# A change to a kernel

A Trainium2 kernel in raw Bass. Each change is traced through the code before it is run; then its result is given, and at the end why.

## The inputs

From the reference program:

~~~python
kernel_name = 'mk_xattn_ffn_d2_seqx_r4_2a03cb'
~~~

The reference program's inputs, by name, type and shape:

~~~text
x: float32 [4, 512, 512]
ctx_2048: float32 [4, 1024, 512]
mask_BxS2_bk0: bool [4, 1024]
L0_xattn_decay: float32 []
L0_xattn_W_in: float32 [512, 512]
L0_xattn_b_in: float32 [512]
L0_xattn_W_out: float32 [512, 512]
L0_xattn_b_out: float32 [512]
L0_xattn_gamma: float32 [512]
L0_xattn_beta: float32 [512]
L0_ffn_SU_ug: float32 [512]
L0_ffn_SU_dp: float32 [2048]
L0_ffn_Wscale_ug: float32 [4096]
L0_ffn_Wscale_dp: float32 [512]
L0_ffn_W_up: float32 [2048, 512]
L0_ffn_W_gate: float32 [2048, 512]
L0_ffn_W_down: float32 [512, 2048]
L1_ffn_gate_kernel: float32 [512, 32]
L1_ffn_gate_proj: float32 [32, 512, 192]
L1_ffn_up_proj: float32 [32, 512, 192]
L1_ffn_down_proj: float32 [32, 192, 512]
~~~

## The kernel

This version passes the check below. Parts that the changes do not touch are left out, as marked.

~~~python
from contextlib import ExitStack
import numpy as np
import concourse.bass as bass
from concourse import mybir
F32 = mybir.dt.float32
F16 = mybir.dt.float16
U8 = mybir.dt.uint8
I32 = mybir.dt.int32
ALU = mybir.AluOpType
ACT = mybir.ActivationFunctionType
AXX = mybir.AxisListType.X
P = 128
B, S, D, T2 = 4, 512, 512, 1024
KC = D // P
TT = S // P
NT = B * TT
INTER = 2048
FC = INTER // P
NE, M, TOPK = 32, 192, 8
# ... lines 20 to 25 left out
NTOK = B * S
NTILE = NTOK * TOPK // P + NE
TABLE = NTILE + 8
LIST = NTOK // P
TW = D + NE
U = 8
AHEAD = U // 2
V = 4
NEWTON = 13
MAGIC = 0x5F3759DF
KEYC = T2 // P
# ... lines 37 to 39 left out
N_S = 32.0
H_S = 64.0
C_S = 64.0
P_S = 1024.0
E_S = 64.0
C_BIN, C_SUG, C_SDP, C_WU, C_WG, C_DEC = 0, KC, 2 * KC, 2 * KC + FC, 2 * KC + 2 * FC, 2 * KC + 3 * FC
# ... lines 46 to 51 stand in the diff
    at = 3 * slot + place
# ... lines 53 to 65 stand in the diff
    return None, None, None
def wait(eng, sem, value):
    if isinstance(value, int) and value <= 0:
        return
    eng.wait_ge(sem, value)
# ... lines 71 to 73 left out
def build(nc, a_x, a_ctxT, a_ctx, a_mask, a_winT, a_woutT, a_cols, a_rows, a_wug, a_wdT,
          a_gk, a_exp, a_ident, a_had, a_tri, d_exp, d_list, d_tok, a_out):
    ctx = ExitStack()
    with ctx:
        def sb(name, shape, dt):
            return ctx.enter_context(nc.sbuf_tensor(name, shape, dt))
        def sem(name):
            return ctx.enter_context(nc.semaphore(name))
        X = sb("X", [P, NT * D], F32)
        HT = sb("HT", [P, 8192], F32)
        Z = sb("Z", [P, TT, D], F32)
        SUMM = sb("SUMM", [P, B, D], F32)
        ROWS = sb("ROWS", [P, 4, D], F32)
        COLS = sb("COLS", [P, NCOL], F32)
        BIG = sb("BIG", [P, 24576], F32)
        EX = sb("EX", [P, 3072], F32)
        ident = sb("ident", [P, P], F32)
        had = sb("had", [P, 2, P], F16)
        st = sb("st", [P, TT, 6], F32)
        mv = sb("mv", [P, TT, 2], F32)
        sm = sb("sm", [P, 16], F32)
        SG = sb("SG", [P, 2, FC], F32)
        cm = sb("cm", [P, KC, B], F32)
        sT = sb("sT", [P, KC, B], F32)
        valid = sb("valid", [P, B], F32)
        attn = sb("attn", [P, 2, 6], F32)
        nw = sb("nw", [P, 4, TT], F32)
        gk = sb("gk", [P, KC, NE], F32)
        gkh = sb("gkh", [P, KC, NE], F16)
        gkl = sb("gkl", [P, KC, NE], F16)
        tri = sb("tri", [P, 4, P], F16)
        RT = sb("RT", [P, 4, TT, NE], F32)
        G = sb("G", [P, 2, TT, NE], F32)
        SEL = sb("SEL", [P, TT, NE], F16)
        SELS = sb("SELS", [P, NE], F16)
        M8 = sb("M8", [P, TT, 8], F32)
        RS = sb("RS", [P, 2, TT], F32)
        RI = sb("RI", [P, 3, TT * NE], I32)
        RP = sb("RP", [P, TT * NE], F32)
        EOFF = sb("EOFF", [P, TT, NE], F32)
# ... lines 114 to 119 stand in the diff
            v = t[:, start:start + n].bitcast(F16)
            if len(shape) == 2:
                return v.rearrange("p (a b) -> p a b", a=shape[0])
            return v
        def f32(t, start, shape):
            v = t[:, start:start + int(np.prod(shape))]
            if len(shape) == 2:
                return v.rearrange("p (a b) -> p a b", a=shape[0])
            return v
        cxT = [f32(BIG, i * 4096, (KC, T2)) for i in range(B)]
        winT = f32(BIG, 16384, (KC, D))
        woutT = f32(BIG, 18432, (KC, D))
        vrow = BIG[:, 20480:20480 + T2]
        ones = BIG[:, 21504:21504 + T2]
        junk = BIG[:, 22528:22528 + T2]
        ssum = EX[0:B, 2048:2048 + D]
        WA = [f32(X, TT * D, (FC, P)), f32(X, 2 * TT * D, (FC, P)), f32(HT, 2048, (FC, P))]
        WB = f32(X, 3 * TT * D, (FC, P))
        Sh = f16(EX, 0, (FC, P))
        Sl = f16(EX, 1024, (FC, P))
        wug = f16(BIG, 0, (FC // 2, 2 * KC * 512))
        wst = [f32(HT, 4096, (KC, 512)), f32(HT, 6144, (KC, 512))]
        wst += [f32(BIG, 8192 + i * 2048, (KC, 512)) for i in range(4)] + wst
        w2h = f16(BIG, 16384, (FC, D))
        w2l = f16(BIG, 20480, (FC, D))
# ... lines 145 to 149 left out
        Z16 = Z[:, :, :].bitcast(F16)
        uh = [Z16[:, :, k * 2 * P:k * 2 * P + P] for k in range(KC)]
        ul = [Z16[:, :, k * 2 * P + P:(k + 1) * 2 * P] for k in range(KC)]
        gs = [EX[:, i * 512:(i + 1) * 512] for i in range(2)]
        af = [EX[:, 1024 + i * 512:1536 + i * 512] for i in range(2)]
        ah = [f16(EX, 2048 + i * 256, (512,)) for i in range(2)]
        al = [f16(EX, 2560 + i * 256, (512,)) for i in range(2)]
        cTst = f32(HT, 4096, (KC, T2))
        cTh = [f16(BIG, i * 8192, (KC, T2)) for i in range(2)]
        cTl = [f16(BIG, i * 8192 + 2048, (KC, T2)) for i in range(2)]
        cNh = [f16(BIG, i * 8192 + 4096, (KEYC, D)) for i in range(2)]
# ... lines 161 to 167 stand in the diff
        pTl = f16(EX, 2560, (KEYC, P))
        spare_rows = BIG[:, 23552:23552 + NE * LIST].bitcast(I32)
        est = [HT[:, 4096 + i * EH:4096 + (i + 1) * EH] for i in range(2)]
# ... lines 171 to 174 left out
        we = f16(BIG, 0, (2 * E16,))
        o = E16
        xg = [BIG[:, o + i * TW:o + (i + 1) * TW] for i in range(U)]
        o += U * TW
        yt = [BIG[:, o + i * D:o + (i + 1) * D] for i in range(V)]
        o += V * D
        xh = [f16(BIG, o + i * D // 2, (KC, P)) for i in range(2)]
        xl = [f16(BIG, o + D + i * D // 2, (KC, P)) for i in range(2)]
        o += 2 * D
        eg = [BIG[:, o + i * M:o + (i + 1) * M] for i in range(2)]
        o += 2 * M
        ea = [BIG[:, o + i * 2 * P:o + (i + 1) * 2 * P] for i in range(2)]
        o += 4 * P
        eah = [f16(BIG, o + i * P, (2 * P,)) for i in range(2)]
        eal = [f16(BIG, o + (2 + i) * P, (2 * P,)) for i in range(2)]
        zrow = BIG[:, o + 4 * P:o + 4 * P + TW]
        o = [0]
        def ex(n, dt=F32, p=P):
            v = EX[0:p, o[0]:o[0] + n]
# ... lines 194 to 200 stand in the diff
        CH = ex(1, F16)
        TWK = ex(4 * TABLE, p=1).rearrange("p (a t) -> p a t", a=4)
        TAB = ex(5 * TABLE, I32, p=1).rearrange("p (a t) -> p a t", a=5)
        TCUM = ex(NE, I32, p=1)
        GIX = ex(U, I32)
        def xt(tile):
            return X[:, bass.ds(tile * D, D)]
        s_const, s_rows, s_wio, s_x, s_gk, s_mask, s_out = (sem(n) for n in (
# ... lines 209 to 212 left out
        s_cT, s_cN = sem("keys_landed"), sem("values_landed")
        s_est = [sem(f"expert_half_landed{i}") for i in range(2)]
        s_eh, s_el, s_el2, s_eo = sem("expert_half_hi"), sem("expert_half_lo"), sem("expert_rows_lo"), sem("expert_half_stored")
# ... lines 216 to 223 left out
        s_tr, s_thi, s_tlo, s_hd = (sem(n) for n in (
            "transposed", "transposed_hi", "transposed_lo", "hadamard_done"))
        s_g, s_u, s_silu, s_a, s_ah, s_al, s_dn, s_x2 = (sem(n) for n in (
# ... lines 227 to 230 left out
        s_bias, s_val = sem("bias_ready"), sem("valid_ready")
        s_cth, s_ctl, s_cnh, s_cnl = (sem(n) for n in ("keys_hi", "keys_lo", "values_hi", "values_lo"))
        s_sc, s_s, s_mx, s_nm, s_p, s_pt, s_pth, s_ptl, s_rc, s_rv, s_rd, s_xr = (sem(n) for n in (
# ... lines 234 to 236 left out
        s_gkh, s_gkl, s_rc0 = sem("router_hi"), sem("router_lo"), sem("router_consts")
        s_lg, s_L, s_m8, s_mr, s_sel, s_dif, s_rex, s_gx, s_gs, s_grc, s_G = (sem(n) for n in (
            "logits_product", "logits_ready", "top8_ready", "top8_replaced", "selection_ready", "logits_minus_max",
            "router_exp", "selected_exp", "selected_sum", "selected_inverse", "routing_weights_ready"))
# ... lines 241 to 244 left out
        s_lst, s_zst, s_gst, s_res, s_zr, s_spare, s_idx = (sem(n) for n in (
# ... lines 246 to 251 left out
        s_add = [sem(f"tile_added{i}") for i in range(V)]
# ... lines 253 to 257 left out
        def _(sp):
            sp.dma_start(COLS[:, :], a_cols).then_inc(s_const, 16)
            for b in range(B):
                sp.dma_start(cxT[b], a_ctxT[b].rearrange("(k p) t -> p k t", p=P)).then_inc(s_cx[b], 16)
            sp.dma_start(winT, a_winT.rearrange("(k p) e -> p k e", p=P)).then_inc(s_wio, 16)
            sp.dma_start(woutT, a_woutT.rearrange("(k p) e -> p k e", p=P)).then_inc(s_wio, 16)
            def load_x(first, last):
                sp.dma_start(X[:, first * D:last * D].rearrange("p (t d) -> p t d", d=D),
                             a_x[first * P:last * P, :].rearrange("(t p) d -> p t d", p=P)).then_inc(s_x, 16)
            load_x(0, TT)
            sp.dma_start(ROWS[:, :, :], a_rows).then_inc(s_rows, 16)
# ... lines 269 to 271 left out
            sp.wait_ge(s_rc0, 1)
# ... lines 273 to 284 left out
            def store_half(e, h):
                dst = d_exp[bass.ds(e, 1), :, :].rearrange("a p w -> p (a w)")
                nl = (EH, EL - EH)[h]
                sp.dma_start(dst[:, h * EH:(h + 1) * EH], eoh).then_inc(s_eo, 16)
                sp.dma_start(dst[:, EW + h * EH:EW + h * EH + nl], eol[:, 0:nl]).then_inc(s_eo, 16)
# ... lines 290 to 293 left out
            load_x(TT, NT)
            with sp.Fori(0, NE - 1) as e:
                for h in range(2):
# ... lines 297 to 308 stand in the diff
                    sp.wait_ge(s_cnl, b)
                sp.dma_start(cNst, a_ctx[b].rearrange("(c p) d -> p c d", p=P)).then_inc(s_cN, 16)
            def store_routed(b):
                rows = d_tok[b * S:(b + 1) * S, :].rearrange("(t p) w -> p t w", p=P)
                sp.wait_ge(s_h, TT * (R_ROUND[b] + 1))
# ... lines 314 to 324 stand in the diff
            load_values(2)
            store_routed(0)
            load_keys(3)
            load_values(3)
            store_routed(1)
            store_routed(2)
            for b in range(B):
                sp.wait_ge(s_xr, TT * (b + 1))
# ... lines 333 to 335 left out
            def load_expert(e, h):
                src = d_exp[bass.ds(e, 1), :, :].rearrange("a p w -> p (a w)")
                sp.dma_start(we[:, h * E16:(h + 1) * E16], src).then_inc(s_wl, 16)
# ... lines 339 to 345 stand in the diff
                sp.wait_ge(s_ids[i], B // 2 * 16 * TT * TOPK)
            sp.dma_start(IDX[:, 0:NE * LIST], d_list.rearrange("(p c) a -> p (c a)", p=P)).then_inc(s_idx, 16)
            sp.wait_ge(s_tab, 1)
# ... lines 349 to 354 left out
            for w in range(V):
                sp.wait_ge(s_add[w], 16 + 16 * (NTILE // V))
        @block.gpsimd
        def _(pool):
            pool.iota(spare_rows, pattern=[[0, NE * LIST]], base=NTOK, channel_multiplier=1).then_inc(s_rc0, 1)
            pool.iota(IDS[:, :], pattern=[[P, NT]], base=0, channel_multiplier=1).then_inc(s_rc0, 1)
# ... lines 361 to 366 stand in the diff
            def load_slice(s):
                pool.dma_start(WA[s % 3], a_wdT[:, s * P:(s + 1) * P].rearrange("(c p) d -> p c d", p=P))\
                    .then_inc(s_wd[s % 3], 16)
# ... lines 370 to 372 left out
            for s in range(4):
                pool.wait_ge(s_wd[s % 3], 16 * (s // 3 + 1))
                src, dst = WA[s % 3], WB
                for n, h in enumerate((1, 2)):
                    i = src.rearrange("p (g t h) d -> p g t (h d)", t=2, h=h)
                    q = dst.rearrange("p (g t h) d -> p g t (h d)", t=2, h=h)
                    if s or n:
                        pool.wait_ge(s_fly, 4 * s + 2 * n)
                    pool.tensor_tensor(q[:, :, 0, :], i[:, :, 0, :], i[:, :, 1, :], ALU.add).then_inc(s_fly, 1)
                    pool.tensor_tensor(q[:, :, 1, :], i[:, :, 0, :], i[:, :, 1, :], ALU.subtract).then_inc(s_fly, 1)
                    src, dst = dst, src
# ... lines 384 to 387 left out
            with pool.Fori(0, B // 2) as it:
# ... lines 389 to 392 left out
                            pool.indirect_dma_start(d_list, bass.IndirectOffsetOnAxis(ap=POS[:, j, t, c:c + 1], axis=0),
                                                    IDC[:, j, t:t + 1], None).then_inc(s_ids[j], 16)
# ... lines 395 to 413 stand in the diff
                    pool.wait_ge(s_add[u % V], n * 16 + 16)
                pool.tensor_copy(GIX[:, u:u + 1], IDX[:, bass.ds(col, 1)]).then_inc(s_gi, 1)
                wait_apart(pool, s_gi, t + 1, s_ppassed)
                pool.indirect_dma_start(xg[u], None, d_tok, bass.IndirectOffsetOnAxis(ap=GIX[:, u:u + 1], axis=0))\
                    .then_inc(s_xg[u], 16)
            def add(t, u):
                first = pool.value_load(TAB[0:1, 4, bass.ds(t, 1)], min_val=0, max_val=NTILE - 1)
                for w in range(V):
                    pool.wait_ge(s_add[w], ((first + (V - 1 - w)) // V) * 16 + 16)
                wait_apart(pool, s_y, t + 1, s_ppassed)
                pool.indirect_dma_start(a_out, bass.IndirectOffsetOnAxis(ap=GIX[:, u:u + 1], axis=0), yt[u % V], None,
                                        compute_op=ALU.add).then_inc(s_add[u % V], 16)
            for t in range(AHEAD):
                gather(t, t, None)
            for u in range(U):
                gather(u + AHEAD, (u + AHEAD) % U, 1 if u + AHEAD >= U else None)
                add(u, u)
            with pool.Fori(1, NTILE // U) as it:
                for u in range(U):
                    t = it * U + u
                    gather(t + AHEAD, (u + AHEAD) % U, it * (U // V) + (u + AHEAD - U) // V + 1)
                    add(t, u)
        @block.scalar
        def _(act):
            act.wait_ge(s_const, 16)
            act.activation(sm[:, 0:1], COLS[:, C_DEC:C_DEC + 1], ACT.Sigmoid).then_inc(s_dec, 1)
            def fold_split_hi(s):
                act.wait_ge(s_fly, 4 * (s + 1))
                wait(act, s_w2p, 4 * s)
                act.activation(Sh, WA[s % 3], ACT.Copy, scale=W_S).then_inc(s_sh, 1)
            def fold_hi(s):
                act.wait_ge(s_w2p, 4 * s + 4)
                act.activation(w2h[:, :, s * P:(s + 1) * P], PS[:, 4:8, :].rearrange("p g (c n) -> p (g c) n", n=P), ACT.Copy,
                               scale=1.0 / N_S).then_inc(s_w2h, 1)
            def ffn_weights_hi(first, last):
                for c in range(first, last):
# ... lines 450 to 452 left out
                    act.activation(wug[:, c, 0:KC * 512], wst[c].rearrange("p k f -> p (k f)"), ACT.Copy, scale=W_S)\
                        .then_inc(s_wuh, 1)
            def transposed_hi(count, dst, bank, scale):
                act.wait_ge(s_tr, count)
# ... lines 457 to 459 left out
                act.activation(dst, src, ACT.Copy, scale=scale).then_inc(s_thi, 1)
            def chunk_hi(b, k):
                transposed_hi(b * 4 + (k + 1), uh[k], 2 + k % 2, COLS[:, C_SUG + k:C_SUG + k + 1])
            def hadamard_hi(b, j):
                act.wait_ge(s_hd, b * 4 + (j + 1))
                act.activation(had_hi(b, j), PS[:, 2 + j % 2, :], ACT.Copy).then_inc(s_thi, 1)
            def ffn_chunk(F, f, p):
                act.wait_ge(s_g, F + 1)
                act.activation(gs[p], PS[:, 0, :], ACT.Silu, scale=SG[:, 1, f]).then_inc(s_silu, 1)
                act.wait_ge(s_a, F + 1)
                act.activation(ah[p], af[p], ACT.Copy).then_inc(s_ah, 1)
            def split_half(e, h):
                act.wait_ge(s_est[h], e * 16 + 16)
                act.wait_ge(s_eo, e * 64 + (1 + 32 * h))
                act.activation(eoh, est[h], ACT.Copy, scale=E_S).then_inc(s_eh, 1)
# ... lines 475 to 499 left out
            def round_hi(q, k, dst, bank):
                transposed_hi(q * 4 + (k + 1), dst, bank, H_S)
# ... lines 502 to 514 left out
            def next_queries(f):
                if f in (9, 10):
                    for k in (2 * f - 18, 2 * f - 17):
                        round_hi(Q_ROUND[0], k, had_hi(0, k), 2 + k % 2)
            with act.Fori(0, B - 1) as b:
                ffn_chunks(b, 0, FC // 2)
                second_half(b, next_ffn(b + 1))
            ffn_chunks(B - 1, 0, FC // 2)
# ... lines 523 to 531 stand in the diff
                wait(act, s_pt, t)
                act.activation(pr, sc, ACT.Exp, bias=attn[:, t % 2, 1:2], accum_out=attn[:, t % 2, 2:3])\
                    .then_inc(s_p, 1)
            def router_exp(b):
                act.wait_ge(s_dif, b + 1)
                act.activation(RT[:, 3, :, :], RT[:, 2, :, :], ACT.Exp).then_inc(s_rex, 1)
            def side(b, slot, place):
                what, of, k = beside(b, slot, place)
                if what == "q":
                    round_hi(Q_ROUND[of], k, had_hi(of, k), 7)
                elif what == "r":
                    round_hi(R_ROUND[of], k, rh[:, k, :], 7)
            act.wait_ge(s_gk, 16)
            act.activation(gkh[:, :, :], gk[:, :, :], ACT.Copy, scale=E_S).then_inc(s_gkh, 1)
            act.wait_ge(s_dn, B * FC)
# ... lines 547 to 549 left out
            for b in range(B):
                for slot in range(TT):
                    t = b * TT + slot
                    act.wait_ge(s_pt, t + 1)
                    wait(act, s_rd, t)
# ... lines 555 to 569 stand in the diff
            router_exp(B - 1)
            def tile_hi(t, p):
                act.wait_ge(s_xt, t + 1)
                act.activation(xh[p], PS[:, p, :].rearrange("p (k n) -> p k n", n=P), ACT.Copy, scale=H_S).then_inc(s_xh, 1)
            def tile_silu(t, p):
                act.wait_ge(s_ug, t + 1)
                act.activation(eg[p], PS[:, 2 + p, 0:M], ACT.Silu, scale=1.0 / (H_S * E_S)).then_inc(s_es, 1)
            def hidden_hi(t, p):
                act.wait_ge(s_at, t + 1)
                act.activation(eah[p], PS[:, 4, 0:2 * P], ACT.Copy).then_inc(s_ah2, 1)
# ... lines 580 to 590 left out
        def _(dve):
# ... lines 592 to 600 left out
            v.tensor_tensor_scan(vrow, sm[:, 0:1].to_broadcast([P, T2]), ones, 0.0, ALU.mult, ALU.add)\
                .then_inc(s_pre, 1)
            dve.wait_ge(s_pre, 4)
            v.reduce_sum(sm[:, 1:2], vrow, AXX).then_inc(s_pre, 1)
            dve.wait_ge(s_pre, 5)
            v.tensor_scalar(sm[:, 2:2 + KC], COLS[:, C_BIN:C_BIN + KC], sm[:, 1:2], 1.0 / T2, ALU.mult, ALU.mult)\
                .then_inc(s_pre, 1)
            for b in range(B):
                dve.wait_ge(s_cx[b], 16)
                for k in range(KC):
                    if b or k:
                        dve.wait_ge(s_ttr, b * KC + k)
                    v.tensor_tensor_reduce(out=junk, in0=cxT[b][:, k, :], in1=vrow[:, ::-1], scale=1.0, scalar=0.0,
                                           op0=ALU.mult, op1=ALU.add, accum_out=cm[:, k, b:b + 1]).then_inc(s_ttr, 1)
            def fold_split_lo(s):
                dve.wait_ge(s_sh, s + 1)
                v.scalar_tensor_tensor(Sl, WA[s % 3], W_S, Sh, ALU.mult, ALU.subtract).then_inc(s_sl, 1)
            def fold_lo(s):
                dve.wait_ge(s_w2h, s + 1)
                v.scalar_tensor_tensor(w2l[:, :, s * P:(s + 1) * P], PS[:, 4:8, :].rearrange("p g (c n) -> p (g c) n", n=P),
                                       1.0 / N_S, w2h[:, :, s * P:(s + 1) * P], ALU.mult, ALU.subtract).then_inc(s_w2l, 1)
            def ffn_weights_lo(first, last):
                for c in range(first, last):
                    dve.wait_ge(s_wuh, c + 1)
                    v.scalar_tensor_tensor(wug[:, c, KC * 512:2 * KC * 512], wst[c].rearrange("p k f -> p (k f)"), W_S,
                                           wug[:, c, 0:KC * 512], ALU.mult, ALU.subtract).then_inc(s_wul, 1)
# ... lines 627 to 633 left out
            def inverse_root(m):
                steps = m * NEWTON
                var, half, y, work = (nw[:, i, :] for i in range(4))
                v.tensor_scalar(var, mv[:, :, 1], EPS, None, ALU.add).then_inc(s_nw, 1)
# ... lines 638 to 640 left out
                v.tensor_scalar(y.bitcast(I32), work.bitcast(I32), -1, MAGIC, ALU.mult, ALU.add).then_inc(s_nw, 1)
                v.tensor_scalar(half, var, -0.5, None, ALU.mult).then_inc(s_nw, 1)
                for i in range((NEWTON - 4) // 3):
                    dve.wait_ge(s_nw, steps + (4 + 3 * i))
                    v.tensor_tensor(work, y, half, ALU.mult).then_inc(s_nw, 1)
                    dve.wait_ge(s_nw, steps + (5 + 3 * i))
                    v.tensor_tensor(work, work, y, ALU.mult).then_inc(s_nw, 1)
# ... lines 648 to 655 stand in the diff
            def mixer_ln(b, stage):
                tile = b * TT
                rstd = nw[:, 2, :]
                if stage == 0:
                    moments(b * 3, lambda t: xt(tile + t))
                elif stage == 1:
                    inverse_root(b * 3)
                    for t in range(TT):
                        v.scalar_tensor_tensor(Z[:, t, :], xt(tile + t), rstd[:, t:t + 1], summ(b), ALU.mult, ALU.add)\
                            .then_inc(s_z, 1)
                elif stage == 2:
                    wait_apart(dve, s_z, b * 16 + 4, s_passed)
                    moments(b * 3 + 1, lambda t: Z[:, t, :])
                elif stage == 3:
                    inverse_root(b * 3 + 1)
                    for t in range(TT):
                        v.scalar_tensor_tensor(Z[:, t, :], Z[:, t, :], mv[:, t, 0:1], ROWS[:, 0, :],
                                               ALU.subtract, ALU.mult).then_inc(s_z, 1)
                    for t in range(TT):
                        v.tensor_tensor(xt(tile + t), xt(tile + t), ROWS[:, 1, :], ALU.add).then_inc(s_z, 1)
                elif stage == 4:
                    for t in range(TT):
                        dve.wait_ge(s_z, b * 16 + (9 + t))
                        v.scalar_tensor_tensor(xt(tile + t), Z[:, t, :], rstd[:, t:t + 1], xt(tile + t),
                                               ALU.mult, ALU.add).then_inc(s_z, 1)
                elif stage == 5:
                    wait_apart(dve, s_z, b * 16 + 16, s_passed)
                    moments(b * 3 + 2, lambda t: xt(tile + t))
                elif stage == 6:
# ... lines 685 to 694 stand in the diff
                dve.wait_ge(s_thi, b * 8 + (k + 1))
                v.scalar_tensor_tensor(ul[k], PS[:, 2 + k % 2, :].rearrange("p (a n) -> p a n", n=P),
                                       COLS[:, C_SUG + k:C_SUG + k + 1], uh[k], ALU.mult, ALU.subtract).then_inc(s_tlo, 1)
            def hadamard_lo(b, j):
                dve.wait_ge(s_thi, b * 8 + (5 + j))
                v.tensor_tensor(had_lo(b, j), PS[:, 2 + j % 2, :], had_hi(b, j), ALU.subtract).then_inc(s_tlo, 1)
            def ffn_chunk(F, f, p):
                dve.wait_ge(s_silu, F + 1)
                dve.wait_ge(s_u, F + 1)
                v.scalar_tensor_tensor(af[p], PS[:, 1, :], SG[:, 0, f], gs[p], ALU.mult, ALU.mult).then_inc(s_a, 1)
                dve.wait_ge(s_ah, F + 1)
                v.tensor_tensor(al[p], af[p], ah[p], ALU.subtract).then_inc(s_al, 1)
            def split_half(e, h):
                dve.wait_ge(s_eh, e * 2 + (h + 1))
                if h == 0:
                    v.scalar_tensor_tensor(eol, est[0], E_S, eoh, ALU.mult, ALU.subtract).then_inc(s_el, 1)
                else:
                    nl = EL - EH
                    v.scalar_tensor_tensor(eol[:, 0:nl], est[1][:, 0:nl], E_S, eoh[:, 0:nl], ALU.mult, ALU.subtract)\
                        .then_inc(s_el2, 1)
                    dve.wait_ge(s_el2, e + 1)
                    v.scalar_tensor_tensor(eoh[ML:P, nl:EH], est[1][ML:P, nl:EH], E_S, eoh[ML:P, nl:EH],
                                           ALU.mult, ALU.subtract).then_inc(s_el, 1)
            def ffn_add(b):
                dve.wait_ge(s_dn, b * FC + FC)
                for t in range(TT):
                    v.scalar_tensor_tensor(Z[:, t, :], PS[:, 4 + t, :], N_S / (U_S * W_S * INTER ** 0.5), ROWS[:, 3, :], ALU.mult, ALU.mult)\
                        .then_inc(s_y2, 1)
                for t in range(TT):
                    dve.wait_ge(s_y2, b * TT + (t + 1))
                    v.tensor_tensor(xt(b * TT + t), xt(b * TT + t), Z[:, t, :], ALU.add).then_inc(s_x2, 1)
# ... lines 726 to 729 left out
            for k in range(KC):
                v.tensor_scalar(sT[:, k, :], PS[:, 0, k * B:(k + 1) * B], 1.0 / T2, sm[:, 2 + k:3 + k],
                                ALU.mult, ALU.add).then_inc(s_sT, 1)
# ... lines 733 to 736 left out
            def spread(b):
                dve.wait_ge(s_smp, b + 1)
                v.tensor_tensor(SUMM[:, b, :], PS[:, 2 + b % 2, :], ROWS[:, 2, :], ALU.add).then_inc(s_summ, 1)
# ... lines 740 to 782 left out
            def round_lo(q, k, hi, lo, bank):
                dve.wait_ge(s_thi, copied_before(q) + k + 1)
                v.scalar_tensor_tensor(lo, PS[:, bank, :], H_S, hi, ALU.mult, ALU.subtract).then_inc(s_tlo, 1)
            with dve.Fori(0, FC // 4) as i:
                for p in range(2):
                    ffn_chunk((B - 1) * FC + i * 2 + p, bass.ds(i * 2 + p, 1), p)
                    split_half((B - 1) * (FC // 2) + i, p)
            for f in range(FC // 2, FC):
# ... lines 791 to 811 stand in the diff
            def softmax_tile(t):
                p, b = t % 2, t // TT
                dve.wait_ge(s_sc, t + 1)
                wait(dve, s_p, t)
                v.scalar_tensor_tensor(sc, PS[:, 2 * p:2 * p + 2, :].rearrange("p a n -> p (a n)"),
                                       D ** -0.5 / (H_S * C_S), bias[:, b * T2:(b + 1) * T2], ALU.mult, ALU.add)\
                    .then_inc(s_s, 1)
                dve.wait_ge(s_s, t + 1)
                v.reduce_max(attn[:, p, 0:1], sc, AXX).then_inc(s_mx, 1)
                dve.wait_ge(s_mx, t + 1)
                v.tensor_scalar(attn[:, p, 1:2], attn[:, p, 0:1], -1.0, None, ALU.mult).then_inc(s_nm, 1)
            def readout_add(t):
# ... lines 824 to 827 left out
                v.tensor_tensor(attn[:, p, 4:5], attn[:, p, 3:4], valid[:, b:b + 1], ALU.mult).then_inc(s_rv, 1)
                dve.wait_ge(s_rv, t + 1)
                dve.wait_ge(s_rd, t + 1)
                v.scalar_tensor_tensor(xt(t), PS[:, 6, :], attn[:, p, 4:5], xt(t), ALU.mult, ALU.add).then_inc(s_xr, 1)
            def choose(b):
                j = b % 2
                dve.wait_ge(s_lg, b + 1)
                v.tensor_scalar(RT[:, 0, :, :], PS[:, 7, 0:TT * NE].rearrange("p (t e) -> p t e", e=NE),
                                1.0 / (H_S * E_S), None, ALU.mult).then_inc(s_L, 1)
                wait_apart(dve, s_L, b + 1, s_passed)
                for t in range(TT):
                    v.max(M8[:, t, :], RT[:, 0, t, :]).then_inc(s_m8, 1)
                wait_apart(dve, s_m8, b * TT + TT, s_passed)
                for t in range(TT):
                    v.match_replace(RT[:, 1, t, :], M8[:, t, :], RT[:, 0, t, :], -3e38).then_inc(s_mr, 1)
                v.tensor_tensor(RT[:, 2, :, :], RT[:, 0, :, :], M8[:, :, 0:1].to_broadcast([P, TT, NE]), ALU.subtract)\
                    .then_inc(s_dif, 1)
                dve.wait_ge(s_mr, b * TT + TT)
                v.tensor_tensor(SEL[:, :, :], RT[:, 0, :, :], RT[:, 1, :, :], ALU.not_equal).then_inc(s_sel, 1)
                dve.wait_ge(s_sel, b + 1)
                dve.wait_ge(s_rex, b + 1)
                v.tensor_tensor(RT[:, 1, :, :], SEL[:, :, :], RT[:, 3, :, :], ALU.mult).then_inc(s_gx, 1)
                dve.wait_ge(s_gx, b + 1)
                v.reduce_sum(RS[:, 0, :], RT[:, 1, :, :], AXX).then_inc(s_gs, 1)
                dve.wait_ge(s_gs, b + 1)
                v.reciprocal(RS[:, 1, :], RS[:, 0, :]).then_inc(s_grc, 1)
                dve.wait_ge(s_grc, b + 1)
                wait(dve, s_gst, 16 * (b - 1))
                v.scalar_tensor_tensor(G[:, j, :, :], RT[:, 1, :, :], 1.0 / E_S,
                                       RS[:, 1, :].unsqueeze(2).to_broadcast([P, TT, NE]), ALU.mult, ALU.mult).then_inc(s_G, 1)
            def place(b):
# ... lines 859 to 865 left out
                v.tensor_tensor(RP[:, :], RI[:, 1, :], RI[:, 2, :], ALU.add).then_inc(s_ro, 1)
                dve.wait_ge(s_ro, steps + 3)
                v.tensor_tensor(RP[:, :], RP[:, :], EOFF[:, :, :].rearrange("p t e -> p (t e)"), ALU.add).then_inc(s_ro, 1)
# ... lines 869 to 874 left out
                v.tensor_copy(IDC[:, j, :], IDS[:, bass.ds(b * TT, TT)]).then_inc(s_idc, 1)
                dve.wait_ge(s_idc, b + 1)
                dve.wait_ge(s_ro, steps + (5 + TT))
                v.tensor_scalar(POS[:, j, :, :], M8[:, :, :], -1.0, None, ALU.add).then_inc(s_pos, 1)
# ... lines 879 to 893 stand in the diff
                    round_lo(Q_ROUND[of], k, had_hi(of, k), had_lo(of, k), 7)
# ... lines 895 to 902 stand in the diff
                    dve.wait_ge(s_pth, t + 1)
# ... lines 904 to 926 stand in the diff
            for k in range(KC):
# ... lines 928 to 934 stand in the diff
            v.tensor_scalar(CI[0:NE, 1:2], CI[0:NE, 0:1], 7, None, ALU.logical_shift_right).then_inc(s_tq, 1)
            dve.wait_ge(s_tq, 2)
# ... lines 937 to 941 left out
            v.tensor_scalar(TCMP[0:NE, :], TROW[0:NE, :], CE[0:NE, 0:1], None, ALU.is_ge).then_inc(s_tq, 1)
            dve.wait_ge(s_tp, 3)
            erow, start = PS[0:1, 2, 0:TABLE], PS[0:1, 2, TABLE:2 * TABLE]
            trow = TROW[0:1, :]
            v.tensor_scalar(TAB[:, 0, :], erow, NE - 1.0, None, ALU.min).then_inc(s_tq, 1)
            v.tensor_scalar(TAB[:, 1, :], erow, NE - 1.0, 1.0, ALU.min, ALU.add).then_inc(s_tq, 1)
            v.scalar_tensor_tensor(TWK[:, 0, :], erow, float(LIST), trow, ALU.mult, ALU.add).then_inc(s_tq, 1)
            v.tensor_tensor(TWK[:, 2, :], trow, start, ALU.subtract).then_inc(s_tq, 1)
            v.tensor_scalar(TCUM[:, :], PS[0:1, 2, 2 * TABLE:2 * TABLE + NE], 1.0, None, ALU.add).then_inc(s_tq, 1)
# ... lines 951 to 953 left out
            v.tensor_tensor(TWK[:, 1, :], TWK[:, 0, :], start, ALU.subtract).then_inc(s_tq, 1)
            v.scalar_tensor_tensor(TWK[:, 3, :], erow, float(NE), TWK[:, 2, :], ALU.is_ge, ALU.mult).then_inc(s_tq, 1)
            dve.wait_ge(s_tq, 15)
            v.tensor_scalar(TAB[:, 2, :], TAB[:, 2, :], E16, None, ALU.mult).then_inc(s_tq, 1)
# ... lines 958 to 963 stand in the diff
                v.scalar_tensor_tensor(xl[p], PS[:, p, :].rearrange("p (k n) -> p k n", n=P), H_S, xh[p],
                                       ALU.mult, ALU.subtract).then_inc(s_xl, 1)
            def hidden_lo(t, p):
                dve.wait_ge(s_ah2, t + 1)
                v.tensor_tensor(eal[p], PS[:, 4, 0:2 * P], eah[p], ALU.subtract).then_inc(s_al2, 1)
# ... lines 969 to 973 left out
            def weigh(t, u, n):
                e = dve.value_load(TAB[0:1, 0, bass.ds(t, 1)], min_val=0, max_val=NE - 1)
                dve.wait_ge(s_ed, t + 2)
                dve.wait_ge(s_add[u % V], n * 16 + 16)
                v.tensor_scalar(yt[u % V], PS[:, 5 + u % 2, :], xg[u][:, bass.ds(e + D, 1)], None, ALU.mult).then_inc(s_y, 1)
# ... lines 979 to 981 left out
            with dve.Fori(0, NTILE // U) as it:
                for u in range(U):
# ... lines 984 to 987 left out
                    weigh(t, u, it * (U // V) + u // V)
        @block.tensor
        def _(pe):
# ... lines 991 to 1004 left out
            for b in range(B):
                wait(pe, s_summ, b - 1)
                mm(PS[:, 2 + b % 2, :], ident[0:B, b:b + 1].to_broadcast([B, P]), ssum, start=True, stop=True).then_inc(s_smp, 1)
            def fold(s):
                pe.wait_ge(s_sl, s + 1)
                wait(pe, s_w2l, s)
# ... lines 1011 to 1016 left out
            def transpose_chunk(src, bank, k):
                for t in range(TT):
                    last = nc.tensor.transpose(PS[:, bank, t * P:(t + 1) * P], src[:, t, k * P:(k + 1) * P], ident[:, :])
                last.then_inc(s_tr, 1)
            def chunk_in_turn(E, k):
                wait(pe, s_tlo, E + (k - 1))
# ... lines 1023 to 1047 left out
            def down(F, f, p, first, end):
# ... lines 1049 to 1054 left out
                last.then_inc(s_dn, 1)
# ... lines 1056 to 1098 left out
            def scores(t):
                p, b, slot = t % 2, t // TT, t % TT
                wait(pe, s_s, t - 1)
                if slot == 0:
                    pe.wait_ge(s_ctl, b + 1)
                    pe.wait_ge(s_tlo, copied_before(Q_ROUND[b]) + KC)
                for n in range(2):
                    for k in range(KC):
                        ts = slice(slot * P, (slot + 1) * P)
                        last = three(PS[:, 2 * p + n, :], had_hi(b, k)[:, ts], had_lo(b, k)[:, ts],
                                     cTh[b % 2][:, k, n * 512:(n + 1) * 512], cTl[b % 2][:, k, n * 512:(n + 1) * 512],
                                     k == 0, k == KC - 1)
                last.then_inc(s_sc, 1)
            def chunk_alone(src, q, k, ranked):
                if k == 0:
                    pe.wait_ge(s_h, q * TT + TT)
                    wait(pe, s_rk, ranked)
                pe.wait_ge(s_tlo, copied_before(q) + k)
                transpose_chunk(src, 7, k)
            def logits(q):
# ... lines 1119 to 1125 left out
            def rank(b):
# ... lines 1127 to 1133 left out
                    last = mm(out, tri[:, 2, :], SELS[:, :], start=False, stop=True)
                last.then_inc(s_rkp, 1)
            pe.wait_ge(s_gkl, 1)
# ... lines 1137 to 1151 stand in the diff
                    pe.wait_ge(s_p, t + 1)
                    wait(pe, s_ptl, t)
                    for c in range(KEYC):
                        last = nc.tensor.transpose(PS[:, 4 + c // 4, (c % 4) * P:(c % 4 + 1) * P], pr[:, c * P:(c + 1) * P], ident[:, :])
                    last.then_inc(s_pt, 1)
                    side(b, slot, 0)
                    if t < NT - 1:
                        scores(t + 1)
                    side(b, slot, 1)
                    pe.wait_ge(s_ptl, t + 1)
                    wait(pe, s_xr, t)
                    if slot == 0:
# ... lines 1164 to 1168 left out
                    side(b, slot, 2)
            pe.wait_ge(s_h, TT * (R_ROUND[B - 1] + 1))
            for k in range(KC):
                transpose_chunk(Z, k, k)
            logits(R_ROUND[B - 1])
            rank(B - 1)
# ... lines 1175 to 1179 left out
            mm(PS[0:1, 2, 0:TABLE], tri[0:NE, 2, 0:1], TCMP[0:NE, :], start=True, stop=True)
            mm(PS[0:1, 2, TABLE:2 * TABLE], CH[0:NE, 0:1], TCMP[0:NE, :], start=True, stop=True)
            mm(PS[0:1, 2, 2 * TABLE:2 * TABLE + NE], CH[0:NE, 1:2], tri[0:NE, 3, 0:NE], start=True, stop=True)\
# ... lines 1183 to 1251 left out
    before = np.triu(np.ones((P, P)))
# ... lines 1253 to 1281 left out
~~~

## The check

Each version is built for the chip and then run in the instruction-level simulator with its race detector on. The run must end, and the outputs must be finite and agree with the reference within bounds. A version can fail by a data race, a semaphore race, a deadlock, NaN or inf, wrong values, a read of memory that it has not written, or a refusal by the build. The simulator fills memory that was never written with NaN and refuses most reads of bytes that still belong to an earlier tile.

## Change 1, to the kernel above

~~~diff
--- before.py
+++ after.py
@@ -46,6 +46,7 @@
 NCOL = C_DEC + 1
 Q_ROUND = {0: 4, 1: 5, 2: 6, 3: 8}
 R_ROUND = {0: 7, 1: 9, 2: 10, 3: 11}
+CHOOSE = (None, 3, 3, 2)
 def copied_before(q):
     return KC * (q + min(q, B))
 def beside(b, slot, place):
@@ -53,13 +54,13 @@
     chunks = []
     if b == 0:
         chunks += [(2 + k, "q", 1, k) for k in range(KC)]
-    if b + 2 < B:
-        chunks.append((11, "q", b + 2, 0))
-    if 0 < b < B - 1:
-        chunks += [(k - 1, "q", b + 1, k) for k in range(1, KC)]
-    if b:
-        chunks += [(3 + k, "r", b - 1, k) for k in range(KC)]
-        chunks += [(7, "logits", b - 1, 0), (8, "rank", b - 1, 0)]
+    elif b < B - 1:
+        chunks += [(k, "q", b + 1, k) for k in range(KC)]
+        chunks += [(4 + k, "r", b - 1, k) for k in range(KC)]
+        chunks += [(8, "logits", b - 1, 0), (10, "rank", b - 1, 0)]
+    else:
+        chunks += [(2 + k, "r", b - 1, k) for k in range(KC)]
+        chunks += [(6, "logits", b - 1, 0), (7, "rank", b - 1, 0)]
     for when, *what in chunks:
         if when == at:
             return what
@@ -114,6 +115,8 @@
         POS = sb("POS", [P, 2, TT, 8], I32)
         IDS = sb("IDS", [P, NT], I32)
         IDC = sb("IDC", [P, 2, TT], I32)
+        TROW = sb("TROW", [P, TABLE], F32)
+        first = sb("first", [1, 16], F32)
         PS = ctx.enter_context(nc.psum_tensor("PS", [P, 8, 512], F32))
         def f16(t, start, shape):
             n = int(np.prod(shape)) // 2
@@ -161,7 +164,8 @@
         cNl = [f16(BIG, i * 8192 + 6144, (KEYC, D)) for i in range(2)]
         cNst = f32(BIG, 16384, (KEYC, D))
         bias = BIG[:, 20480:24576]
-        mask = EX[:, 0:1024].bitcast(U8)
+        cT0 = f32(BIG, 8192, (KC, T2))
+        mask = BIG[:, 12288:13312].bitcast(U8)
         sc = EX[:, 0:1024]
         pr = EX[:, 1024:2048]
         pTh = f16(EX, 2048, (KEYC, P))
@@ -194,7 +198,6 @@
             o[0] += n
             return v if dt is F32 else v.bitcast(dt)
         IDX = ex(NE * LIST + 1, I32)
-        TROW = ex(TABLE)
         TCMP = ex(TABLE // 2, F16)
         CE = ex(1)
         CI = ex(2, I32)
@@ -297,12 +300,15 @@
                     sp.wait_ge(s_el, e * 2 + (h + 1))
                     store_half(e, h)
                     load_half(e + 1, h)
-            for h in range(2):
-                sp.wait_ge(s_el, 2 * NE - 1 + h)
-                store_half(NE - 1, h)
+            sp.wait_ge(s_el, 2 * NE - 1)
+            store_half(NE - 1, 0)
+            sp.wait_ge(s_u, B * FC)
+            sp.dma_start(cT0, a_ctxT[0].rearrange("(k p) t -> p k t", p=P)).then_inc(s_cT, 16)
+            sp.dma_start(mask, a_mask).then_inc(s_mask, 16)
+            sp.wait_ge(s_el, 2 * NE)
+            store_half(NE - 1, 1)
             def load_keys(b):
-                if b:
-                    sp.wait_ge(s_ctl, b)
+                sp.wait_ge(s_ctl, b)
                 sp.dma_start(cTst, a_ctxT[b].rearrange("(k p) t -> p k t", p=P)).then_inc(s_cT, 16)
             def load_values(b):
                 if b:
@@ -314,11 +320,9 @@
                 sp.dma_start(rows[:, :, 0:D], Z[:, :, :]).then_inc(s_zst, 16)
                 sp.wait_ge(s_G, b + 1)
                 sp.dma_start(rows[:, :, D:TW], G[:, b % 2, :, :]).then_inc(s_gst, 16)
+            sp.wait_ge(s_dn, B * FC)
+            load_values(0)
             sp.wait_ge(s_eo, 1 + 64 * NE)
-            load_keys(0)
-            sp.wait_ge(s_dn, B * FC)
-            sp.dma_start(mask, a_mask).then_inc(s_mask, 16)
-            load_values(0)
             load_keys(1)
             load_values(1)
             load_keys(2)
@@ -339,7 +343,7 @@
             load_expert(0, 0)
             sp.wait_ge(s_wl, 16)
             load_expert(1, 1)
-            sp.wait_ge(s_zr, 3)
+            sp.wait_ge(s_zr, 1)
             sp.dma_start(d_tok[NTOK:NTOK + P, :], zrow).then_inc(s_spare, 16)
             sp.dma_start(a_out[NTOK:NTOK + P, :], zrow[:, 0:D]).then_inc(s_spare, 16)
             for i in range(2):
@@ -361,6 +365,10 @@
             pool.iota(EOFF[:, :, :], pattern=[[0, TT], [LIST, NE]], base=1, channel_multiplier=0,
                       allow_small_or_imprecise_dtypes=True).then_inc(s_rc0, 1)
             pool.memset(SELS[:, :], 0.0).then_inc(s_ss, 1)
+            pool.iota(TROW[:, :], pattern=[[1, TABLE]], base=0, channel_multiplier=0,
+                      allow_small_or_imprecise_dtypes=True).then_inc(s_rc0, 1)
+            for w in range(V):
+                pool.dma_start(first[:, 4 * w:4 * w + 4], a_x[0:1, 4 * w:4 * w + 4]).then_inc(s_add[w], 16)
             pool.sem_inc(s_idu, 1)
             pool.sem_inc(s_eo, 1)
             pool.sem_inc(s_ed, 1)
@@ -395,19 +403,12 @@
                 for j in range(2):
                     pool.wait_ge(s_ids[j], it * (16 * TT * TOPK) + 16 * TT * TOPK)
                 pool.sem_inc(s_idu, 1)
-            pool.wait_ge(s_xr, NT)
-            pool.memset(zrow, 0.0).then_inc(s_zr, 1)
-            pool.iota(IDX[:, NE * LIST:NE * LIST + 1], pattern=[[0, 1]], base=NTOK, channel_multiplier=1).then_inc(s_zr, 1)
-            pool.iota(TROW, pattern=[[1, TABLE]], base=0, channel_multiplier=0,
-                      allow_small_or_imprecise_dtypes=True).then_inc(s_zr, 1)
             pool.wait_ge(s_idx, 16)
             pool.wait_ge(s_tab, 1)
             pool.wait_ge(s_zst, 16 * B)
             pool.wait_ge(s_gst, 16 * B)
             pool.wait_ge(s_res, 16 * B)
             pool.wait_ge(s_spare, 32)
-            for w in range(V):
-                pool.dma_start(yt[w][0:1, :], d_tok[NTOK:NTOK + 1, 0:D]).then_inc(s_add[w], 16)
             def gather(t, u, n):
                 col = pool.value_load(TAB[0:1, 3, bass.ds(t, 1)], min_val=0, max_val=NE * LIST)
                 if n is not None:
@@ -523,9 +524,10 @@
             second_half(B - 1, next_queries)
             def keys_hi(b):
                 act.wait_ge(s_cT, b * 16 + 16)
-                act.activation(cTh[b % 2], cTst, ACT.Copy, scale=C_S).then_inc(s_cth, 1)
+                act.activation(cTh[b % 2], cTst if b else cT0, ACT.Copy, scale=C_S).then_inc(s_cth, 1)
             def values_hi(b):
                 act.wait_ge(s_cN, b * 16 + 16)
+                act.wait_ge(s_val, 1)
                 act.activation(cNh[b % 2], cNst, ACT.Copy, scale=C_S).then_inc(s_cnh, 1)
             def exp_tile(t):
                 act.wait_ge(s_nm, t + 1)
@@ -555,15 +557,15 @@
                     act.activation(pTh, PS[:, 4:6, :].rearrange("p b (c n) -> p (b c) n", n=P), ACT.Copy, scale=P_S)\
                         .then_inc(s_pth, 1)
                     side(b, slot, 0)
+                    if slot == CHOOSE[b]:
+                        router_exp(b - 1)
                     side(b, slot, 1)
                     if t < NT - 1:
                         exp_tile(t + 1)
-                    if slot == 0 and b < B - 1:
+                    if slot == (1 if b else 0) and b < B - 1:
                         keys_hi(b + 1)
-                    if slot == 1 and b < B - 1:
+                    if slot == (2 if b else 1) and b < B - 1:
                         values_hi(b + 1)
-                    if slot == 2 and b:
-                        router_exp(b - 1)
                     side(b, slot, 2)
             for k in range(KC):
                 round_hi(R_ROUND[B - 1], k, rh[:, k, :], k)
@@ -648,8 +650,8 @@
                     dve.wait_ge(s_nw, steps + (6 + 3 * i))
                     v.scalar_tensor_tensor(y, work, 1.5, y, ALU.add, ALU.mult).then_inc(s_nw, 1)
                 dve.wait_ge(s_nw, steps + NEWTON)
-            def normalise(q, tile, rstd, dst):
-                wait(dve, s_tr, q * 4)
+            def normalise(used, tile, rstd, dst):
+                wait(dve, s_tr, used * 4)
                 for t in range(TT):
                     v.tensor_scalar(dst[:, t, :], xt(tile + t), mv[:, t, 0:1], rstd[:, t:t + 1],
                                     ALU.subtract, ALU.mult).then_inc(s_h, 1)
@@ -685,10 +687,10 @@
                     inverse_root(b * 3 + 2)
                 else:
                     normalise(b, tile, rstd, Z)
-            def layer_norm(q, b, dst):
+            def layer_norm(q, b, dst, used):
                 moments(q + 2 * B, lambda t: xt(b * TT + t))
                 inverse_root(q + 2 * B)
-                normalise(q, b * TT, nw[:, 2, :], dst)
+                normalise(used, b * TT, nw[:, 2, :], dst)
             def summ(b):
                 return SUMM[:, :, :].rearrange("p b d -> p (b d)")[:, bass.ds(b * D, D)]
             def chunk_lo(b, k):
@@ -791,21 +793,14 @@
                 ffn_chunk((B - 1) * FC + f, slice(f, f + 1), f % 2)
                 split_half((B - 1) * (FC // 2) + f // 2, f % 2)
                 if f == 8:
-                    layer_norm(Q_ROUND[0], 0, Z)
+                    layer_norm(Q_ROUND[0], 0, Z, B)
                 if f in (9, 10):
                     for k in (2 * f - 18, 2 * f - 17):
                         round_lo(Q_ROUND[0], k, had_hi(0, k), had_lo(0, k), 2 + k % 2)
             ffn_add(B - 1)
-            dve.wait_ge(s_mask, 16)
-            v.tensor_scalar(bias, mask, 1.0, 1e30, ALU.subtract, ALU.mult).then_inc(s_bias, 1)
-            v.reduce_max(valid[:, :], mask.rearrange("p (b t) -> p b t", b=B), AXX).then_inc(s_val, 1)
-            dve.wait_ge(s_val, 1)
-            v.tensor_scalar(valid[:, :], valid[:, :], 1.0 / (P_S * C_S), None, ALU.mult).then_inc(s_val, 1)
-            dve.wait_ge(s_bias, 1)
-            dve.wait_ge(s_x2, NT)
             def keys_lo(b):
                 dve.wait_ge(s_cth, b + 1)
-                v.scalar_tensor_tensor(cTl[b % 2], cTst, C_S, cTh[b % 2], ALU.mult, ALU.subtract).then_inc(s_ctl, 1)
+                v.scalar_tensor_tensor(cTl[b % 2], cTst if b else cT0, C_S, cTh[b % 2], ALU.mult, ALU.subtract).then_inc(s_ctl, 1)
             def values_lo(b):
                 dve.wait_ge(s_cnh, b + 1)
                 v.scalar_tensor_tensor(cNl[b % 2], cNst, C_S, cNh[b % 2], ALU.mult, ALU.subtract).then_inc(s_cnl, 1)
@@ -879,15 +874,13 @@
                 v.reduce_sum(RT[:, 0, 0, :], SEL[:, :, :].rearrange("p t e -> p e t"), AXX).then_inc(s_ro, 1)
                 dve.wait_ge(s_ro, steps + (6 + TT))
                 v.tensor_tensor(SELS[:, :], SELS[:, :], RT[:, 0, 0, :], ALU.add).then_inc(s_ss, 1)
-            dve.wait_ge(s_val, 2)
-            dve.wait_ge(s_rc0, 3)
+            dve.wait_ge(s_rc0, 4)
             dve.wait_ge(s_gkh, 1)
             v.scalar_tensor_tensor(gkl[:, :, :], gk[:, :, :], E_S, gkh[:, :, :], ALU.mult, ALU.subtract).then_inc(s_gkl, 1)
-            dve.wait_ge(s_x2, NT)
             def route_ln(b):
                 dve.wait_ge(s_xr, (b + 1) * TT)
                 wait(dve, s_zst, 16 * b)
-                layer_norm(R_ROUND[b], b, Z)
+                layer_norm(R_ROUND[b], b, Z, (R_ROUND[b - 1] if b else Q_ROUND[0]) + 1)
             def side(b, slot, place_):
                 what, of, k = beside(b, slot, place_)
                 if what == "q":
@@ -895,8 +888,15 @@
                 elif what == "r":
                     round_lo(R_ROUND[of], k, rh[:, k, :], rl[:, k, :], 7)
             keys_lo(0)
+            dve.wait_ge(s_mask, 16)
+            v.tensor_scalar(bias, mask, 1.0, 1e30, ALU.subtract, ALU.mult).then_inc(s_bias, 1)
+            dve.wait_ge(s_bias, 1)
             softmax_tile(0)
+            v.reduce_max(valid[:, :], mask.rearrange("p (b t) -> p b t", b=B), AXX).then_inc(s_val, 1)
+            dve.wait_ge(s_val, 1)
+            v.tensor_scalar(valid[:, :], valid[:, :], 1.0 / (P_S * C_S), None, ALU.mult).then_inc(s_val, 1)
             values_lo(0)
+            dve.wait_ge(s_val, 2)
             for b in range(B):
                 for slot in range(TT):
                     t = b * TT + slot
@@ -904,23 +904,23 @@
                     v.scalar_tensor_tensor(pTl, PS[:, 4:6, :].rearrange("p b (c n) -> p (b c) n", n=P), P_S, pTh,
                                            ALU.mult, ALU.subtract).then_inc(s_ptl, 1)
                     side(b, slot, 0)
+                    if slot == CHOOSE[b]:
+                        choose(b - 1)
                     if t < NT - 1:
                         softmax_tile(t + 1)
                     side(b, slot, 1)
                     if slot == 0 and b:
                         route_ln(b - 1)
                     if slot == 0 and b == 0:
-                        layer_norm(Q_ROUND[1], 1, ROWS)
-                    if slot == 1 and b < B - 1:
+                        layer_norm(Q_ROUND[1], 1, ROWS, 0)
+                    if slot == (2 if b else 1) and b < B - 1:
                         keys_lo(b + 1)
-                    if slot == 2 and b:
-                        choose(b - 1)
-                    if slot == 2 and b < B - 1:
+                    if slot == (3 if b else 2) and b < B - 1:
                         values_lo(b + 1)
-                    if slot == 3 and b:
+                    if slot == CHOOSE[b]:
                         place(b - 1)
-                    if slot == 3 and b + 2 < B:
-                        layer_norm(Q_ROUND[b + 2], b + 2, ROWS)
+                    if slot == (1 if b else 3) and b + 2 < B:
+                        layer_norm(Q_ROUND[b + 2], b + 2, ROWS, Q_ROUND[b + 1] + 1)
                     readout_add(t)
                     side(b, slot, 2)
             route_ln(B - 1)
@@ -928,7 +928,8 @@
                 round_lo(R_ROUND[B - 1], k, rh[:, k, :], rl[:, k, :], k)
             choose(B - 1)
             place(B - 1)
-            dve.wait_ge(s_zr, 3)
+            v.memset(zrow, 0.0).then_inc(s_zr, 1)
+            v.tensor_scalar(IDX[:, NE * LIST:NE * LIST + 1], IDS[:, 0:1], NTOK, None, ALU.add).then_inc(s_zr, 1)
             dve.wait_ge(s_tp, 1)
             v.tensor_scalar(CI[0:NE, 0:1], PS[0:NE, 0, 0:1], P - 1.0, None, ALU.add).then_inc(s_tq, 1)
             dve.wait_ge(s_tq, 1)
@@ -958,6 +959,7 @@
             v.tensor_scalar(TAB[:, 3, :], TWK[:, 1, :], float(NE * LIST), None, ALU.min).then_inc(s_tq, 1)
             v.tensor_tensor(TAB[:, 4, :], TWK[:, 3, :], start, ALU.add).then_inc(s_tq, 1)
             dve.wait_ge(s_tq, 18)
+            dve.wait_ge(s_zr, 2)
             dve.sem_inc(s_tab, 1)
             def tile_lo(t, p):
                 dve.wait_ge(s_xh, t + 1)
@@ -1137,15 +1139,15 @@
             def side(b, slot, place):
                 what, of, k = beside(b, slot, place)
                 if what == "q":
-                    chunk_alone(ROWS, Q_ROUND[of], k, max(b - 1 + (slot == 3), 0))
+                    chunk_alone(ROWS, Q_ROUND[of], k, max(b - 1, 0))
                 elif what == "r":
                     chunk_alone(Z, R_ROUND[of], k, of)
                 elif what == "logits":
                     logits(R_ROUND[of])
                 elif what == "rank":
                     rank(of)
+            scores(0)
             pe.wait_ge(s_x2, NT)
-            scores(0)
             for b in range(B):
                 for slot in range(TT):
                     t = b * TT + slot
~~~

### Trace

1. Hunks in order.
- `CHOOSE` and `beside`: reorder Q, R, logits and rank on bank 7.
- `TROW` and `first` become own tensors; `TROW` leaves EX.
- `cT0` = BIG 8192..12288; `mask` moves to BIG 12288..13312.
- SP: last expert store is split; `cT0` and mask load after `s_u`; `s_zr` wait 3→1.
- Pool: early `TROW` iota and four primer DMAs on `s_add`; the late zrow/IDX/TROW block and the yt primers go.
- ACT: `values_hi` waits `s_val`; `router_exp`, `keys_hi`, `values_hi` move.
- DVE: `normalise` takes `used`; mask work moves after `keys_lo(0)`; two `s_x2` waits go; `choose`, `place` and the norms move; zrow and IDX tail become DVE work.
- PE: `scores(0)` precedes the `s_x2` wait; `ranked` changes.

2. Space. X 32768, HT 32768, Z+SUMM+ROWS 24576, BIG 98304, EX 12288 give 200704. COLS has 57 columns, 228 bytes. The small tensors ident to IDC come to 10112, so 211044 before. `TROW` adds 168·4 = 672 and `first` 64: 211780. The Trainium skill's SBUF page gives about 208 KiB usable, 212992. It fits with about 1,200 bytes over; rounding a few small tensors up to 32 bytes costs far less.

3. Does loading `cT0` and mask overwrite live `wug`? `wug` covers BIG 0..16384, 2048 per chunk; the load hits chunks 4 to 6. `sp.wait_ge(s_u, B * FC)` is 64, the last up product. The PE product lines are left out, but matmuls complete in program order as the TensorE page states, and f = 15 should use chunk 7 (14336 on). Nothing printed contradicts it.

4. Can SP's `s_u` wait starve the expert stores? `split_half(31,1)` on ACT needs `s_eo` 31·64+33, met once `store_half(31,0)` lands, and that is issued before the `s_u` wait. Chunk 15's product needs no store issued after the `s_u` wait. No cycle.

5. `cT0` shares BIG 8192..12288 with `cTh[1]` and `cTl[1]`. `keys_hi(1)` waits `s_cT` 32; the second 16 comes from `load_keys(1)`, after `sp.wait_ge(s_ctl, b)` with b=1, hence after `keys_lo(0)` read `cT0`. Mask shares with `cNh[1]`: `values_hi` waits `s_val` 1, from `reduce_max`, itself behind `dve.wait_ge(s_bias, 1)`. Both mask readers are finished. `load_keys(1)` into HT follows `s_eo` 1+64·NE, so est is free.

6. Could `values_hi(0)` waiting on `s_val` lock up? DVE reaches `reduce_max` after `softmax_tile(0)`, which needs `s_sc` 1; `scores(0)` needs `s_ctl` 1, which needs only `keys_hi(0)`. ACT's order there is left out, but either order of `exp_tile(0)` and `values_hi(0)` runs. `bias` overwrites `w2l`, after `ffn_add(B-1)` waited `s_dn`.

7. The removed `s_x2` waits on DVE: a same-engine read-after-write there is unsafe without a wait or an explicit drain. First later reads of `xt` are `layer_norm(Q_ROUND[1], 1, ROWS, 0)` and `readout_add(0)`, both after `dve.wait_ge(s_pth, 1)`. That follows `s_pt` 1, which PE raises after `pe.wait_ge(s_x2, NT)`. The order holds through PE and ACT. `scores(0)` before that wait writes banks 0 and 1 only; their last readers finished before `s_al`, which the last down product must have consumed. Banks 4 to 7, read by `ffn_add`, are written after the wait.

8. Round order. PE transposes: b=0 Q1 at 2..5; b=1 Q2 at 0..3, R0 at 4..7; b=2 Q3, R1; b=3 R2; then R3. These are rounds 5,6,7,8,9,10,11. DVE norms: Q1 (b0 slot 0), Q2 (b0 slot 3), R0 (b1 slot 0), Q3 (b1 slot 1), R1, R2, R3: the same order, so `s_h`, `s_tr` and `s_nw` counts agree.

9. Is `used` enough? Q1: ROWS was last read by DVE itself, in `ffn_add`, whose products were waited by `s_y2`. Q2: 6·4 = 24, Q1's transposes done. Q3: 28, Q2's done; Q2's k=3 is at position 3 (slot 1 place 0), ahead of DVE's norm in slot 1. R0: 20; R1: 32; R2: 40; R3: 44, each the previous Z round, with `s_zst` as well. No round is overwritten early.

10. Bank 7. Q3's k=0 at b=2 has `ranked` = 1: rank(0) was read by `place(0)` at b=1 slot 3. Q2 at b=1 needs 0. R1 has `of` = 1, R2 has 2. Each later chunk waits `s_tlo`. No bank reuse is open.

11. Deadlock in b=1 slot 3. logits(0) sits at 8 (slot 2 place 2). DVE `choose(0)` follows side 0 and needs `s_rex`; ACT's `router_exp(0)` follows its side 0. PE does `scores(8)`, then rank(0) at 10; DVE does softmax 8, then `place(0)`. `scores(8)` needs keys 2, done in slot 2. For b=3, logits at 6 (slot 2 place 0), choose, `scores`, rank at 7: same shape. It runs.

12. SP's chain: `store_routed(0)` blocks on `s_G` 1 until b=1 slot 3; `load_keys(3)` follows and is consumed at b=2 slot 1. `load_values(3)` waits `s_cnl` 3, from b=1 slot 3; consumed at b=2 slot 2. `load_values(2)` precedes `store_routed(0)`, so b=1 slot 2 is served. `keys_hi(2)` into `cTh[0]` at b=1 slot 1 comes after `scores(3)`; `values_hi(3)` at b=2 slot 2 after readout 7, since ACT has waited a later `s_pt`.

13. Tail. zrow lies in BIG, E16-dependent, perhaps over batch 3's values; DVE's memset follows `readout_add(15)`, which waited `s_rd` 16. IDX column 512 lies in `sc`; `s_pth` 16 closes its ACT read. IDS is covered by `dve.wait_ge(s_rc0, 4)`, and that count matches four iotas, the `TROW` one included. IDS[p,0] = p, plus 2048 is exact in fp32. SP needs only the memset, the first `s_zr` increment on an in-order engine. Pool reads IDX after `s_tab`, behind `dve.wait_ge(s_zr, 2)`.

14. Primers. `first` is written and never read; its name inside `add` is a local of that nested function. Every `add` waits all four `s_add` at 16 or more before its own increment, so no wait at 16 can be filled by another DMA. Gathers into xg now rest on `s_tab` and `s_idx`, both later than all readouts.

15. Weighing. No fault was followed to a failure. The riskiest new access is the `cT0`/mask load over `wug`, and the mask's later reuse by `values_hi(1)`; `sp.wait_ge(s_u, B * FC)` and `act.wait_ge(s_val, 1)` close them. Remaining doubt lies in the unprinted PE waits and the thin SBUF margin. The forecast is a pass.

Verdict before the run: it passes the check (chance of passing: 82 in 100).

### Result

The version passed the check.

## Why change 1 passed

A near version deadlocked:

~~~text
DeadlockException: Deadlock detected!
simulate(): machine quiescent with 48 timeline(s) still parked — deadlock:
  core 0 I-152: parked on SemWait { wait: SyncWait { sync_type: semaphore, id: 150, ant_name: Some("normalised"), wait_mode: sem_ge_imm, wait_value: Some(32), wait_reg: None }, receive_overhead_ns: 0 }
  core 0 I-2305: parked on SemWait { wait: SyncWait { sync_type: semaphore, id: 151, ant_name: Some("transposed"), wait_mode: sem_ge_imm, wait_value: Some(28), wait_reg: None }, receive_overhead_ns: 8 }
[cut]
~~~

From that version to this one:

~~~diff
--- before.py
+++ after.py
@@ -651,6 +651,6 @@
                     v.scalar_tensor_tensor(y, work, 1.5, y, ALU.add, ALU.mult).then_inc(s_nw, 1)
                 dve.wait_ge(s_nw, steps + NEWTON)
-            def normalise(q, tile, rstd, dst):
-                wait(dve, s_tr, q * 4)
+            def normalise(used, tile, rstd, dst):
+                wait(dve, s_tr, used * 4)
                 for t in range(TT):
                     v.tensor_scalar(dst[:, t, :], xt(tile + t), mv[:, t, 0:1], rstd[:, t:t + 1],
@@ -688,8 +688,8 @@
                 else:
                     normalise(b, tile, rstd, Z)
-            def layer_norm(q, b, dst):
+            def layer_norm(q, b, dst, used):
                 moments(q + 2 * B, lambda t: xt(b * TT + t))
                 inverse_root(q + 2 * B)
-                normalise(q, b * TT, nw[:, 2, :], dst)
+                normalise(used, b * TT, nw[:, 2, :], dst)
             def summ(b):
                 return SUMM[:, :, :].rearrange("p b d -> p (b d)")[:, bass.ds(b * D, D)]
@@ -794,5 +794,5 @@
                 split_half((B - 1) * (FC // 2) + f // 2, f % 2)
                 if f == 8:
-                    layer_norm(Q_ROUND[0], 0, Z)
+                    layer_norm(Q_ROUND[0], 0, Z, B)
                 if f in (9, 10):
                     for k in (2 * f - 18, 2 * f - 17):
@@ -881,5 +881,5 @@
                 dve.wait_ge(s_xr, (b + 1) * TT)
                 wait(dve, s_zst, 16 * b)
-                layer_norm(R_ROUND[b], b, Z)
+                layer_norm(R_ROUND[b], b, Z, (R_ROUND[b - 1] if b else Q_ROUND[0]) + 1)
             def side(b, slot, place_):
                 what, of, k = beside(b, slot, place_)
@@ -913,5 +913,5 @@
                         route_ln(b - 1)
                     if slot == 0 and b == 0:
-                        layer_norm(Q_ROUND[1], 1, ROWS)
+                        layer_norm(Q_ROUND[1], 1, ROWS, 0)
                     if slot == (2 if b else 1) and b < B - 1:
                         keys_lo(b + 1)
@@ -921,5 +921,5 @@
                         place(b - 1)
                     if slot == (1 if b else 3) and b + 2 < B:
-                        layer_norm(Q_ROUND[b + 2], b + 2, ROWS)
+                        layer_norm(Q_ROUND[b + 2], b + 2, ROWS, Q_ROUND[b + 1] + 1)
                     readout_add(t)
                     side(b, slot, 2)
~~~

The risk is a wait on transposes of a different buffer. DVE reaches `route_ln(0)` in b=1 slot 0, after its sides for places 0 and 1. `layer_norm(R_ROUND[b], b, Z, (R_ROUND[b - 1] if b else Q_ROUND[0]) + 1)` makes it wait for `s_tr` 5·4 = 20: rounds 0 to 4, the last that read Z.

The near version waited `q * 4` = 28, so it needed all four chunks of Q2, round 6. The message shows a parked wait on "transposed" 28; ACT's `round_hi` for Q2's k=3 waits for 6·4 + 4 = 28 as well, so by the code that line may be DVE's or ACT's, and both are parked. The new `beside` puts k=3 at place 3, slot 1 place 0. PE's `chunk_alone` for k=3 waits for `s_tlo` of k=2, which DVE produces only at slot 0 place 2, after `route_ln(0)`. By the code, `s_tr` stops at 27. The parked wait on "normalised" 32 is likely SP's `store_routed(0)`, 4·(7+1).

The old order had k=3 at slot 0 place 2, needing only k=2's low part from place 1, so 28 was reachable there. Q3's old wait, 32, would have stuck likewise in b=1 slot 1, since R0's chunks run to slot 2 place 1 (not run); it is now 28.

The deciding rule, a wait must not need work queued behind it on its own engine, comes from the code and message.

On a chip. No chip run of this version is shown, and a pass in the simulator leaves that open.

The trace in hindsight. Step 9 decided it: "R0: 20" and "Q3: 28" are among the thresholds that must be both safe and reachable. It tested reachability for Q3 only, through "Q2's k=3 is at position 3 (slot 1 place 0)". For R0 it showed only that the buffer is free, and step 11's deadlock search looked at b=1 slot 3 and at b=3's logits and rank, not at `route_ln(0)` in b=1 slot 0.

One detail of step 9 is false by the code: "with `s_zst` as well" does not hold for R0, whose `wait(dve, s_zst, 16 * b)` has the value 0 and is skipped; no store of Z comes before it, so nothing is lost. Step 3 rested on left-out PE product lines, and step 6 on a left-out ACT order. The pass settles, in the simulator, the load over `wug`, the build's space and that order.

To carry over. When chunks are reordered across slots, recheck each cumulative wait by hand: together with the other waits ahead of the overwrite it must cover the last use of its own buffer, and none of its increments may depend on work the waiting engine issues later.
